# A change to a kernel

A Trainium2 kernel in raw Bass. Each change is traced through the code before it is run; then its result is given, and at the end why.

## The inputs

From the reference program:

~~~python
kernel_name = 'mk_hybrid_d1_jaxref_r8_acf71f'
_drawn_inputs = setup_inputs
def setup_inputs(seed: int=0):
    np.random.seed(seed)
    _w = jnp.asarray
    def _L0_attn_a_setup():
        import jax, jax.numpy as jnp
        import numpy as np
        import math
        D_MODEL = 128
        NUM_HEADS = 16
        key = jax.random.key(seed)
        k1, k2, k3 = jax.random.split(key, 3)
        B, S = (2, 256)
        x = jax.random.normal(k1, (B, S, D_MODEL), dtype=jnp.float32)
        W_kqv = jax.random.normal(k2, (D_MODEL, 3 * D_MODEL), dtype=jnp.float32) * (1.0 / math.sqrt(D_MODEL))
        m = jax.random.normal(k3, (NUM_HEADS, 1, 1), dtype=jnp.float32)
        return {'x': x, 'W_kqv': W_kqv, 'm': m}
    _L0_attn_a_in = _L0_attn_a_setup()
    def _L0_attn_b_setup():
        import jax, jax.numpy as jnp
        import numpy as np
        B, S, D, K = (4, 512, 128, 64)
        key = jax.random.key(seed)
        kx, kq, kk, kv, ko = jax.random.split(key, 5)
        scale = 1.0 / np.sqrt(D)
        return {'x': jax.random.normal(kx, (B, S, D), dtype=jnp.float32), 'Wq': jax.random.uniform(kq, (K, D), dtype=jnp.float32, minval=-scale, maxval=scale), 'Wk': jax.random.uniform(kk, (K, D), dtype=jnp.float32, minval=-scale, maxval=scale), 'Wv': jax.random.uniform(kv, (K, D), dtype=jnp.float32, minval=-scale, maxval=scale), 'Wo': jax.random.uniform(ko, (D, K), dtype=jnp.float32, minval=-1.0 / np.sqrt(K), maxval=1.0 / np.sqrt(K))}
    _L0_attn_b_in = _L0_attn_b_setup()
    def _L0_ffn_setup():
        import jax, jax.numpy as jnp
        import numpy as np
        D_MODEL = 128
        HIDDEN = 512
        NUM_EXPERTS = 8
        TOP_K = 2
        DEPTH = 12
        DEPTH_SCALE = 1.0 / np.sqrt(DEPTH)
        key = jax.random.key(seed)
        k_x, k_r, k_g, k_u, k_d = jax.random.split(key, 5)
        s_in = 1.0 / np.sqrt(D_MODEL)
        s_hid = 1.0 / np.sqrt(HIDDEN)
        return {'x': jax.random.normal(k_x, (2, 256, D_MODEL), dtype=jnp.float32), 'Wr': jax.random.normal(k_r, (D_MODEL, NUM_EXPERTS), dtype=jnp.float32) * s_in, 'Wg': jax.random.normal(k_g, (NUM_EXPERTS, D_MODEL, HIDDEN), dtype=jnp.float32) * s_in, 'Wu': jax.random.normal(k_u, (NUM_EXPERTS, D_MODEL, HIDDEN), dtype=jnp.float32) * s_in, 'Wd': jax.random.normal(k_d, (NUM_EXPERTS, HIDDEN, D_MODEL), dtype=jnp.float32) * s_hid}
    _L0_ffn_in = _L0_ffn_setup()
    _d = {'L0_attn_a_x': _L0_attn_a_in['x'], 'L0_attn_a_W_kqv': _L0_attn_a_in['W_kqv'], 'L0_attn_a_m': _L0_attn_a_in['m'], 'L0_attn_b_Wq': _L0_attn_b_in['Wq'], 'L0_attn_b_Wk': _L0_attn_b_in['Wk'], 'L0_attn_b_Wv': _L0_attn_b_in['Wv'], 'L0_attn_b_Wo': _L0_attn_b_in['Wo'], 'L0_ffn_Wr': _L0_ffn_in['Wr'], 'L0_ffn_Wg': _L0_ffn_in['Wg'], 'L0_ffn_Wu': _L0_ffn_in['Wu'], 'L0_ffn_Wd': _L0_ffn_in['Wd']}
    _x0 = _d['L0_attn_a_x']
    _d['L0_attn_a_x'] = jax.random.normal(jax.random.fold_in(jax.random.key(seed), 1), (4, 512, 128), dtype=_x0.dtype)
    del _x0
    return _d
def setup_inputs(seed=0):
    import zlib
    import numpy as np
    out = dict(_drawn_inputs(seed))
    spreads = {}
    factors = {}
    for name, (base, spread) in spreads.items():
        noise = np.random.default_rng([zlib.crc32(name.encode()), seed]).standard_normal(out[name].shape)
        drawn = base * np.exp(spread * noise) if base else spread * noise
        out[name] = jnp.asarray(drawn.astype(out[name].dtype))
    for name, factor in factors.items():
        out[name] = (out[name] * factor).astype(out[name].dtype)
    return out
~~~

## The kernel

This version passes the check below. Parts that the changes do not touch are left out, as marked.

~~~python
import concourse.bass as bass
from concourse import mybir
from contextlib import ExitStack
B, S, D = 4, 512, 128
P = 128
T = B * S // P
BT = S // P
H, HD = 16, 8
HG, GH = 4, 4
U = B * HG
E, HID = 8, 512
NJ = HID // P
K2 = 64
N_SLOT_TILES = (2 * B * S + E * (P - 1)) // P
ROW = D + E
NPART = 3
KROWS = 96
PROD0 = KROWS - NPART * NPART * HD
MROWS = KROWS + NPART
UC = GH * S
NEG = -1.0e30
EPS = 1e-5
SEG = [0, S, S + 384, S + 384 + 256]
PCOLS = 1280
MBANKS = [(0, 4, 0), (0, 2, 1), (2, 2, 1)] + [(a, 1, 2) for a in range(4)] + [(a, 1, 3) for a in range(4)]
NM = len(MBANKS)
XGROUPS = [(0, 2, 1, 0), (2, 2, 1, 0), (0, 2, 1, 1), (2, 2, 1, 1), (0, 4, 2, 2), (0, 4, 4, 3)]
NX = len(XGROUPS)
GROUPS_OF_KB = [2, 4, 5, 6]
def build(nc, x, wqk, wv, slopes, wq2, wk2, wv2, wo2, wr, wg, wu, wd, consts, pos_in, out):
    f32, bf16, i32 = mybir.dt.float32, mybir.dt.bfloat16, mybir.dt.int32
    ALU, ACT, AX = mybir.AluOpType, mybir.ActivationFunctionType, mybir.AxisListType
    ds = bass.ds
    ctx = ExitStack()
    with ctx:
        def sb(name, shape, dt=f32):
            return ctx.enter_context(nc.sbuf_tensor(name, shape, dt))
        def sem(name):
            return ctx.enter_context(nc.semaphore(name))
        def dram(name, shape, dt=f32):
            return nc.dram_tensor(name, shape, dt, kind="Internal").ap()
# ... lines 42 to 46 left out
        X = sb("X", [P, T, D])
        XW = sb("XW", [P, T, ROW])
        XNT = sb("XNT", [P, T * P])
        CON = sb("CON", [P, consts.shape[1]])
# ... lines 51 to 75 left out
        WQK = sb("WQK", [P, 2 * D])
        WV = sb("WV", [P, D])
# ... lines 78 to 81 left out
        WR = sb("WR", [P, E])
        WE = sb("WE", [P, 3, E * HID])
        WGU = WE[:, 0:2].rearrange("p i n -> p (i n)")
        WD = WE[:, 2]
        V = sb("V", [P, T, D])
        SCR = sb("SCR", [P, 5 * 4096], bf16)
        early = WE.rearrange("p k n -> p (k n)")
        BIAS = early[0:H, 0:5 * S].bitcast(bf16).rearrange("p (r t) -> p r t", r=10)
        POS = early[0:H, 5 * S:7 * S]
        QKR = [early[:, (7 + 2 * i) * S:(9 + 2 * i) * S].rearrange("p (a n) -> p a n", a=2) for i in range(2)]
        QKP = [early[:, (11 + 3 * g) * S:(14 + 3 * g) * S].bitcast(bf16).rearrange("p (c a n) -> p c a n", c=NPART, a=2)
# ... lines 93 to 97 left out
        QA = [sb(f"QA{i}", [MROWS, UC], bf16) for i in range(HG)]
        KA = [sb(f"KA{i}", [MROWS, UC], bf16) for i in range(HG)]
        PT = [SCR[:, 10240 * i:10240 * (i + 1)].bitcast(f32).rearrange("p (a n) -> p a n", a=GH)
              for i in range(2)]
        VU = [sb(f"VU{i}", [P, BT, GH, 32]) for i in range(2)]
# ... lines 103 to 108 left out
        OT = sb("OT", [P, S])
        rden = sb("rden", [P, BT, GH])
        NRM = [sb(f"NRM{i}", [P, BT, GH, HD]) for i in range(2)]
        PS = ctx.enter_context(nc.psum_tensor("PS", [P, 8, 512], f32))
        ld_x = [sem(f"ld_x{g}") for g in range(B)]
        ld_const, ld_wqkv, ld_small, ld_experts = sem("ld_const"), sem("ld_wqkv"), sem("ld_small"), sem("ld_experts")
        dve_chain, pool_chain, act_chain = sem("dve_chain"), sem("pool_chain"), sem("act_chain")
        ln_var, ln_centred, ln_std, ln_inverse = sem("ln_var"), sem("ln_centred"), sem("ln_std"), sem("ln_inverse")
        ln_done, ln_transposed, xnt_ready = sem("ln_done"), sem("ln_transposed"), sem("xnt_ready")
        consts_cast = sem("consts_cast")
        wq_scaled, k_ones, qk_proj, v_proj, v_copied = (
            sem("wq_scaled"), sem("k_ones"), sem("qk_proj"), sem("v_proj"), sem("v_copied"))
        part1, rest1, part2, part3 = sem("part1"), sem("rest1"), sem("part2"), sem("part3")
        parts_stored = [sem(f"parts_stored{g}") for g in range(B)]
        slopes_spread = sem("slopes_spread")
        bias_built, bias_stored, bias_loaded, slope_split = (
            sem("bias_built"), sem("bias_stored"), sem("bias_loaded"), sem("slope_split"))
        eps_ready = sem("eps_ready")
        vu_cleared = sem("vu_cleared")
        qk_loaded = [sem(f"qk_loaded{i}") for i in range(HG)]
        max_ready, max_used, st_ready, exp_done = (
            sem("max_ready"), sem("max_used"), sem("st_ready"), sem("exp_done"))
        cmax_transposed, negc_ready, cparts_ready, crows_loaded = (
            sem("cmax_transposed"), sem("negc_ready"), sem("cparts_ready"), [sem("crows_loaded0"), sem("crows_loaded1")])
        vu_ready, pv_done, ot_ready, to_ready, normed, x_added = (
            sem("vu_ready"), sem("pv_done"), sem("ot_ready"), sem("to_ready"), sem("normed"), sem("x_added"))
        std, rstd = stat[:, 0, :], stat[:, 1, :]
        def ln_stats(dve, link, LN, g):
            gs = slice(BT * g, BT * g + BT)
            for t in range(BT * g, BT * g + BT):
                last = nc.vector.bn_stats(half_stat[:, t, :], X[:, t, :])
            link(last)
            for t in range(BT * g, BT * g + BT):
                last = nc.vector.bn_aggr(mean_var[:, t, :], half_stat[:, t, :])
            last.then_inc(ln_var, 1)
            dve.wait_ge(ln_var, 4 * LN + g + 1)
            nc.vector.tensor_tensor(XW[:, gs, 0:D], X[:, gs, :], mean_var[:, gs, 0:1].to_broadcast([P, BT, D]),
                                    ALU.subtract).then_inc(ln_centred, 1)
        def ln_scale(dve, link, LN, g):
            gs = slice(BT * g, BT * g + BT)
            dve.wait_ge(ln_std, 4 * LN + g + 1)
            link(nc.vector.reciprocal(rstd[:, gs], std[:, gs]))
            dve.wait_ge(ln_centred, 4 * LN + g + 1)
            nc.vector.tensor_tensor(XW[:, gs, 0:D], XW[:, gs, 0:D], rstd[:, gs].unsqueeze(2).to_broadcast([P, BT, D]),
                                    ALU.mult).then_inc(ln_done, 1)
        def la_pool(pool):
            for g in range(2):
                gs = slice(BT * g, BT * g + BT)
                pool.wait_ge(ln_inverse, g + 1)
                pool.wait_ge(ln_centred, 12 + g + 1)
                nc.gpsimd.tensor_tensor(XW[:, gs, 0:D], XW[:, gs, 0:D],
                                        rstd[:, gs].unsqueeze(2).to_broadcast([P, BT, D]), ALU.mult).then_inc(ln_done, 1)
        def ln_scalar_std(act, LN, g):
            gs = slice(BT * g, BT * g + BT)
            act.wait_ge(ln_var, 4 * LN + g + 1)
            nc.scalar.activation(std[:, gs], mean_var[:, gs, 1], ACT.Sqrt, bias=eps[:, 0:1]).then_inc(ln_std, 1)
        def ln_scalar_copy(act, LN, g):
            act.wait_ge(ln_transposed, 4 * LN + g + 1)
            nc.scalar.activation(XNT[:, S * g:S * g + S], PS[:, g % 2, :], ACT.Copy).then_inc(xnt_ready, 1)
        def ln_tensor(pe, LN, g):
            pe.wait_ge(ln_done, 4 * LN + g + 1)
            if g >= 2:
                pe.wait_ge(xnt_ready, 4 * LN + g - 1)
            for t in range(BT):
                last = nc.tensor.transpose(PS[:, g % 2, P * t:P * t + P], XW[:, BT * g + t, 0:D], ident)
            last.then_inc(ln_transposed, 1)
# ... lines 175 to 177 left out
        OHS = sb("OHS", [P, T, E], bf16)[:, :, :]
# ... lines 179 to 182 left out
        OHLO = SCR[:, 0:4096].rearrange("p (c n) -> p c n", n=P)
        RHS = SCR[:, 4096:4096 + 6 * T * N_SLOT_TILES].rearrange("p (c k n) -> p c k n", c=2 * T, k=3)
# ... lines 185 to 196 left out
        G = [sb(f"G{i}", [P, ROW]) for i in range(4)]
# ... lines 198 to 206 left out
        def ffn_sems(f):
            names = ("onehots oh_tile oh_place xn_stored gath0 gath1 gath2 gath3 gcopied xT xt w gate up silu "
                     "h down wsel y scat0 scat1 carried y_loaded0 y_loaded1 y_loaded2 y_loaded3 out_sum pair_sum")
            return {**{n: sem(f"f{f}_{n}") for n in names.split()}, **ROUTE_SEMS}
        ROUTE_SEMS = {n: sem(n) for n in ("logits", "exp_arg", "pair_exp", "w1", "comb", "ohs", "totals", "prefix",
                                          "tokens", "gidx", "idx", "toff")}
        FS = [ffn_sems(0), ffn_sems(1)]
        DEPTH_SCALE = 12.0 ** -0.5
        NCH = 4
        def route_vector(dve, link, f):
            s = FS[f]
            m1, m2, k1, k2, dlt, w1, w2, ew = (rt[:, i, :] for i in range(8))
            def bt(a):
                return a.unsqueeze(2).to_broadcast([P, T, E])
            def be(a):
                return a.unsqueeze(1).to_broadcast([P, T, E])
            dve.wait_ge(s["logits"], f + 1)
            nc.vector.memset(y_free[:, :], 0.0).then_inc(s["y"], 1)
            LOG = PS[:, 2, 0:T * E].rearrange("p (t e) -> p t e", e=E)
# ... lines 226 to 231 left out
            link(nc.vector.reduce_max(m2, T1, AX.X))
            nc.vector.tensor_tensor(dlt, m2, m1, ALU.subtract).then_inc(s["exp_arg"], 1)
            link(nc.vector.tensor_tensor(T0, T1, bt(m2), ALU.is_ge))
            link(nc.vector.tensor_tensor(T0, T0, be(rev), ALU.mult))
# ... lines 236 to 256 left out
            C = 2 * T // NCH
# ... lines 258 to 283 left out
        def route_pool(pool, link, f):
# ... lines 285 to 292 left out
            C = 2 * T // NCH
# ... lines 294 to 299 left out
        def ffn_tensor(pe, f):
# ... lines 301 to 335 left out
            def transpose_x(q, rnd, n):
                pe.wait_ge(gath[q], 16 * (rnd + 1))
                if not isinstance(n, int) or n:
                    pe.wait_ge(s["xt"], n)
                nc.tensor.transpose(PS[:, 0, 0:P], G[q][:, 0:D], ident).then_inc(s["xT"], 1)
            def gate(par, n):
                pe.wait_ge(s["xt"], n + 1)
                pe.wait_ge(s["w"], n + 1)
                if not isinstance(n, int) or n:
                    pe.wait_ge(s["silu"], n)
                for j in range(NJ):
                    last = nc.tensor.matmul(PS[:, 1 + par, P * j:P * j + P], wcur[par][:, P * j:P * j + P],
                                            xt[par][:, :], start=True, stop=True)
                last.then_inc(s["gate"], 1)
            def up(par, n):
                if not isinstance(n, int) or n:
                    pe.wait_ge(s["h"], n)
                for j in range(NJ):
                    last = nc.tensor.matmul(PS[:, 3 + par, P * j:P * j + P], wcur[par][:, HID + P * j:HID + P * j + P],
                                            xt[par][:, :], start=True, stop=True)
                last.then_inc(s["up"], 1)
            def down(par, n, off):
                pe.wait_ge(s["h"], n + 1)
                pe.wait_ge(s["y"], n + 1)
                for j in range(NJ):
                    last = nc.tensor.matmul(PS[:, 6, 0:D], hs[par][:, P * j:P * j + P], WD[:, ds(off + P * j, P)],
                                            start=(j == 0), stop=(j == NJ - 1))
                last.then_inc(s["down"], 1)
            def tiles(r, left=None):
                for q in range(4 if left is None else left):
                    n, par, nxt = r * 4 + q, q % 2, (q + 1) % 2
                    if left is None or q + 1 < left:
                        gate(nxt, n + 1)
                    off = pe.value_load(te_off[0:1, ds(n, 1)], min_val=0, max_val=HID * (E - 1))
                    if left is None or q + 2 < left:
                        transpose_x((q + 2) % 4, r + (q + 2) // 4, n + 2)
                    if left is None or q + 1 < left:
                        up(nxt, n + 1)
                    down(par, n, off)
# ... lines 375 to 381 left out
        def ffn_scalar_route(act, f):
            s = FS[f]
            act.wait_ge(s["exp_arg"], f + 1)
            nc.scalar.activation(rt[:, 7, :], rt[:, 4, :], ACT.Exp).then_inc(s["pair_exp"], 1)
            C = 2 * T // NCH
            for c in range(NCH):
                cs = slice(C * c, C * c + C)
                act.wait_ge(s["onehots"], 2 * c + 1)
                nc.scalar.activation(RHS[:, cs, 2, :], RHS[:, cs, 0, :], ACT.Copy,
                                     scale=pcol if c < NCH // 2 else pcol2).then_inc(s["oh_place"], 1)
        def load_table(function):
            nc.scalar.activation(table_out[:, :], table_in[:, :], function)
        def ffn_scalar(act, f):
            s = FS[f]
            def xt_copy(par, n):
                act.wait_ge(s["xT"], n + 1)
                nc.scalar.activation(xt[par][:, :], PS[:, 0, 0:P], ACT.Copy).then_inc(s["xt"], 1)
            def weights(par, n):
                off = act.value_load(te_off2[0:1, ds(n, 1)], min_val=0, max_val=2 * HID * (E - 1))
                if not isinstance(n, int) or n >= 2:
                    act.wait_ge(s["up"], n - 1)
                nc.scalar.activation(wcur[par][:, :], WGU[:, ds(off, 2 * HID)], ACT.Copy).then_inc(s["w"], 1)
            def silu(par, n):
                act.wait_ge(s["gate"], n + 1)
                if not isinstance(n, int) or n >= 2:
                    act.wait_ge(s["down"], n - 1)
                nc.scalar.activation(hs[par][:, :], PS[:, 1 + par, :], ACT.Silu).then_inc(s["silu"], 1)
            def tiles(r, left=None):
                for q in range(2 if left is None else left):
                    n = r * 2 + q
                    if left is None or q + 2 < left:
                        weights(q % 2, n + 2)
                    if left is None or q + 1 < left:
                        silu((q + 1) % 2, n + 1)
                    if left is None or q + 2 < left:
                        xt_copy(q % 2, n + 2)
# ... lines 418 to 430 left out
        def ffn_vector(dve, f):
            s = FS[f]
            gath = [s["gath0"], s["gath1"], s["gath2"], s["gath3"]]
            def hprod(par, n):
                dve.wait_ge(s["silu"], n + 1)
                dve.wait_ge(s["up"], n + 1)
                nc.vector.tensor_tensor(hs[par][:, :], hs[par][:, :], PS[:, 3 + par, :], ALU.mult).then_inc(s["h"], 1)
            def weight(q, rnd, n):
                dve.wait_ge(gath[q], 16 * (rnd + 1))
                nc.vector.tensor_tensor(wsel[q % 2][:, :], G[q][:, D:ROW], tsel[:, ds(n, 1), :].rearrange("p a e -> p (a e)"),
                                        ALU.mult).then_inc(s["wsel"], 1)
                dve.wait_ge(s["wsel"], 2 * n + 1)
                nc.vector.reduce_sum(wslot[q][:, :], wsel[q % 2][:, :], AX.X).then_inc(s["wsel"], 1)
            def result(par, q, n):
                dve.wait_ge(s["down"], n + 1)
                dve.wait_ge(s["wsel"], 2 * n + 2)
                if not isinstance(n, int) or n >= 2:
                    dve.wait_ge([s["scat0"], s["scat1"]][par], (n - par) * 8)
                nc.vector.tensor_copy(scur[par][:, :], sidx[:, ds(n, 1)])
                nc.vector.tensor_scalar(ytile[par][:, :], PS[:, 6, 0:D], wslot[q][:, 0:1], None,
                                        ALU.mult).then_inc(s["y"], 1)
            def tiles(r, left=None, gathers=4):
                for q in range(4 if left is None else left):
                    n = r * 4 + q
                    if left is None or q + 2 < left:
                        weight((q + 2) % 4, r + (q + 2) // 4, n + 2)
                    if q < gathers:
                        nc.vector.tensor_copy(gcur[q][:, :], gidx[:, ds(n + 4, 1)]).then_inc(s["gcopied"], 1)
                    if left is None or q + 1 < left:
                        hprod((q + 1) % 2, n + 1)
                    result(q % 2, q, n)
# ... lines 462 to 464 left out
            tiles(0)
            groups, rest = N_SLOT_TILES // 4, N_SLOT_TILES % 4
            with dve.Fori(1, groups - 1) as r:
                tiles(r)
            tiles(groups - 1, gathers=rest)
            tiles(groups, left=rest, gathers=0)
        def carry_wait(pool, s, before):
            if not isinstance(before, int) or before:
                pool.wait_ge(s["carried"], before)
            nc.gpsimd.tensor_tensor(carrier[:, :], zeros16[:, 0:1], zeros16[:, 0:1], ALU.add).then_inc(s["carried"], 1)
        def ffn_pool(pool, f):
# ... lines 476 to 480 left out
            def gather(q, indices):
                nc.gpsimd.indirect_dma_start(G[q][:, :], None, xn_dram[f], bass.IndirectOffsetOnAxis(indices, axis=0),
                                             bounds_check=T * P - 1, oob_is_err=False).then_inc(gath[q], 16)
            def scatter(par, n, before):
                pool.wait_ge(s["y"], n + 2)
                carry_wait(pool, s, before)
                nc.gpsimd.indirect_dma_start(y_dram[f], bass.IndirectOffsetOnAxis(scur[par][:, 0:1], axis=0),
                                             ytile[par][:, :], None, bounds_check=(2 * T + 2) * P - 1,
                                             oob_is_err=True).then_inc(scat[par], 16)
            for n in range(4):
                gather(n, gidx[:, n:n + 1])
            def tiles(r, count=4, gathers=4):
                for q in range(count):
                    n = r * 4 + q
                    if q < gathers:
                        pool.wait_ge(s["xT"], n + 1)
                        pool.wait_ge(s["gcopied"], n + 1)
                        carry_wait(pool, s, 2 * n)
                        gather(q, gcur[q][:, 0:1])
                    scatter(q % 2, n, 2 * n + 1 if q < gathers else n + N_SLOT_TILES - 4)
            pool.wait_ge(s["idx"], f + 1)
            groups, rest = N_SLOT_TILES // 4, N_SLOT_TILES % 4
            tiles(0)
            with pool.Fori(1, groups - 1) as r:
                tiles(r)
            tiles(groups - 1, gathers=rest)
            tiles(groups, count=rest, gathers=0)
        def ffn_sync(sp, f):
            s = FS[f]
            sp.wait_ge(ln_done, 4 * (1 + 2 * f) + 4)
            sp.wait_ge(s["comb"], f + 1)
            sp.dma_start(xn_dram[f].rearrange("(p t) d -> p t d", p=P), XW[:, :, :]).then_inc(s["xn_stored"], 16)
            for i in range(2):
                sp.wait_ge(s[f"scat{i}"], 16 * ((N_SLOT_TILES + 1 - i) // 2))
            for g in range(B):
                for choice, Y in enumerate((Y0, Y1)):
                    y = y_dram[f][T * P * choice:T * P * (choice + 1), :].rearrange("(p t) d -> p t d", p=P)
                    sp.dma_start(Y[:, BT * g:BT * g + BT, :], y[:, BT * g:BT * g + BT, :]).then_inc(s[f"y_loaded{g}"], 16)
        def sum_outputs(dve, f, g):
            s = FS[f]
            gs = slice(BT * g, BT * g + BT)
            if g == 0:
                dve.wait_ge(s["y_loaded0"], 32)
                nc.vector.tensor_tensor(Y0[:, gs, :], Y0[:, gs, :], Y1[:, gs, :], ALU.add).then_inc(s["out_sum"], 1)
                dve.wait_ge(s["out_sum"], 1)
            else:
                dve.wait_ge(s["pair_sum"], g)
            nc.vector.tensor_tensor(X[:, gs, :], X[:, gs, :], Y0[:, gs, :], ALU.add).then_inc(s["out_sum"], 1)
            dve.wait_ge(s["out_sum"], g + 2)
        def pair_sums(pool, f):
            for g in range(1, B):
                pool.wait_ge(FS[f][f"y_loaded{g}"], 32)
                gs = slice(BT * g, BT * g + BT)
                nc.gpsimd.tensor_tensor(Y0[:, gs, :], Y0[:, gs, :], Y1[:, gs, :], ALU.add).then_inc(FS[f]["pair_sum"], 1)
        out_stored, cchain, rden_ready, ld_pos = (
            sem("out_stored"), sem("cchain"), sem("rden_ready"), sem("ld_pos"))
        block = ctx.enter_context(nc.Block())
        RN = SCR[:, 8192:10240].bitcast(f32).rearrange("p (a n) -> p a n", a=2)
        FE = SCR[:, 10240:12288].bitcast(f32).rearrange("p (a n) -> p a n", a=2)
        FQK = SCR[:, 12288:14336].bitcast(f32).rearrange("p (a n) -> p a n", a=2)
        AT = SCR[:, 14336:14336 + 2 * PCOLS].bitcast(f32)
        NT = SCR[:, 16896:16896 + 2 * S].bitcast(f32)
        V1 = sb("V1", [P, 2, BT, P])
        la = {n: sem("la_" + n) for n in ("proj", "vproj", "relu", "exp", "feat", "v", "a", "diag", "rest", "num", "nt",
                                          "fin", "den", "x")}
        def la_tensor(pe):
            def project(b):
                pe.wait_ge(xnt_ready, 8 + b + 1)
                xb = XNT[:, S * b:S * b + S]
                nc.tensor.matmul(PS[:, 2, :], WQ2[:, :, :].rearrange("p i k -> p (i k)"), xb, start=True, stop=True)
                nc.tensor.matmul(PS[:, 3, :], WK2[:, :, :].rearrange("p i k -> p (i k)"), xb, start=True,
                                 stop=True).then_inc(la["proj"], 1)
            def project_values(b):
                if b:
                    pe.wait_ge(la["v"], b)
                for t in range(BT):
                    last = nc.tensor.matmul(PS[:, 0, K2 * t:K2 * t + K2], XNT[:, S * b + P * t:S * b + P * t + P],
                                            WV2[:, :], start=True, stop=True)
                last.then_inc(la["vproj"], 1)
            def scores(b):
                pe.wait_ge(la["feat"], b + 1)
                for kb in range(BT):
                    if b or kb >= 2:
                        pe.wait_ge(la["diag"], BT * b + kb - 1)
                        if kb != 1:
                            pe.wait_ge(la["rest"], 3 * b + max(kb - 1, 0))
                    n = S - P * kb
                    nc.tensor.matmul(PS[:, 4 + kb % 2, 0:n], FQK[:, 1, P * kb:P * kb + P], FQK[:, 0, P * kb:S],
                                     start=True, stop=True).then_inc(la["a"], 1)
            def numerator(b):
                pe.wait_ge(la["v"], b + 1)
                if b:
                    pe.wait_ge(la["nt"], b)
                for kb in range(BT):
                    pe.wait_ge(la["diag"], BT * b + kb + 1)
                    pe.wait_ge(la["rest"], 3 * b + min(kb + 1, 3))
                    last = nc.tensor.matmul(PS[:, 1, P * kb:S], V1[:, b % 2, kb, :], AT[:, SEG[kb]:SEG[kb] + S - P * kb],
                                            start=(kb == 0), stop=(kb == BT - 1), skip_group_check=True)
                last.then_inc(la["num"], 1)
            def output(b):
                pe.wait_ge(la["nt"], b + 1)
                if b:
                    pe.wait_ge(la["x"], b)
                for qb in range(BT):
                    last = nc.tensor.matmul(PS[:, 6 + qb // 2, (D + 1) * (qb % 2):(D + 1) * (qb % 2 + 1)],
                                            NT[:, P * qb:P * qb + P], WO2[:, :], start=True, stop=True)
                last.then_inc(la["fin"], 1)
# ... lines 588 to 604 left out
        def la_scalar(act):
            def exponential(b):
                act.wait_ge(la["proj"], b + 1)
                nc.scalar.activation(RN, PS[:, 2:4, :], ACT.Relu, scale=-1.0).then_inc(la["relu"], 1)
                act.wait_ge(la["relu"], b + 1)
                nc.scalar.activation(FE, RN, ACT.Exp, scale=-1.0).then_inc(la["exp"], 1)
            def values(b):
                act.wait_ge(la["vproj"], b + 1)
                if b >= 2:
                    act.wait_ge(la["num"], b - 1)
                nc.scalar.activation(V1[:, b % 2, :, 0:K2], PS[:, 0, 0:BT * K2].rearrange("p (t m) -> p t m", m=K2),
                                     ACT.Copy).then_inc(la["v"], 1)
            def scores(b):
                for kb in range(BT - 1):
                    act.wait_ge(la["diag"], BT * b + kb + 1)
                    n = S - P * kb
                    nc.scalar.activation(AT[:, SEG[kb] + P:SEG[kb] + n], PS[:, 4 + kb % 2, P:n],
                                         ACT.Copy).then_inc(la["rest"], 1)
            load_table(ACT.Exp)
            exponential(0)
            ln_scalar_copy(act, 2, B - 2)
            ln_scalar_copy(act, 2, B - 1)
            values(0)
            for b in range(B):
                scores(b)
                if b + 1 < B:
                    exponential(b + 1)
                    values(b + 1)
                else:
                    ln_scalar_std(act, 3, 0)
                    ln_scalar_std(act, 3, 1)
                act.wait_ge(la["num"], b + 1)
                if b:
                    act.wait_ge(la["fin"], b)
                nc.scalar.activation(NT, PS[:, 1, :], ACT.Copy).then_inc(la["nt"], 1)
        def la_vector(dve, link):
            def features(b):
                dve.wait_ge(la["exp"], b + 1)
                nc.vector.scalar_tensor_tensor(FQK.rearrange("p a n -> p (a n)"),
                                               PS[:, 2:4, :].rearrange("p a n -> p (a n)"), 0.0,
                                               FE.rearrange("p a n -> p (a n)"), ALU.max,
                                               ALU.add).then_inc(la["feat"], 1)
# ... lines 647 to 659 left out
            def stats(b):
                dve.wait_ge(la["x"], b + 1)
                ln_stats(dve, link, 3, b)
# ... lines 663 to 687 left out
        def _(sp):
# ... lines 689 to 707 left out
            sp.wait_ge(bias_stored, 16 * 10)
            def load_operands(b, hg):
                cols = slice(UC * hg, UC * hg + UC)
                b1 = ds(b, 1)
                for i in range(NPART):
                    r0 = PROD0 + NPART * HD * i
                    sp.dma_start(QA[hg][r0:r0 + NPART * HD, :],
                                 rows_dram[b1, 0, i, :, cols].to_broadcast([NPART, HD, UC])).then_inc(qk_loaded[hg], 16)
                sp.dma_start(KA[hg][PROD0:KROWS, :],
                             rows_dram[b1, 1, :, :, cols].rearrange("o i d n -> o (i d) n")
                             .to_broadcast([NPART, NPART * HD, UC])).then_inc(qk_loaded[hg], 16)
            for g in range(B):
                sp.wait_ge(part3, g + 1)
                for a in range(2):
                    sp.dma_start(parts_dram[g, a].rearrange("i p t -> p i t"),
                                 QKP[g][:, :, a, :]).then_inc(parts_stored[g], 16)
                if g == 0:
                    for hg in range(HG):
                        for side, A in enumerate((QA, KA)):
                            loaded = crows_loaded[hg] if side == 0 and hg < 2 else bias_loaded
                            sp.dma_start(A[hg][0:PROD0, :].rearrange("r (h t) -> r h t", h=GH),
                                         bias_dram[side, :, GH * hg:GH * hg + GH, :]).then_inc(loaded, 16)
                    sp.wait_ge(parts_stored[0], 32)
                    for hg in range(3):
                        load_operands(0, hg)
# ... lines 733 to 740 left out
            def load_max(u, hg):
                sp.wait_ge(cparts_ready, u + 1)
                for i in range(NPART):
                    sp.dma_start(QA[hg][KROWS + i:KROWS + i + 1, :].rearrange("o (k t) -> o k t", t=P),
                                 cparts[hg % 2][:, i, :]).then_inc(crows_loaded[hg % 2], 16)
            def load_expert_part(b, j):
                e = b * 2 + j // 2
                if j % 2 == 0:
                    for i, w in enumerate((wg, wu)):
                        sp.dma_start(WGU[:, ds(e * (2 * HID) + HID * i, HID)],
                                     w[ds(e, 1)].rearrange("o p c -> (o p) c")).then_inc(ld_experts, 16)
                else:
                    sp.dma_start(WD[:, ds(e * HID, HID)].rearrange("p (j c) -> p j c", j=NJ),
                                 wd[ds(e, 1)].rearrange("o (j p) c -> p (o j) c", p=P)).then_inc(ld_experts, 16)
# ... lines 755 to 778 left out
        def _(pool):
            count = [0]
            def link(ins):
                count[0] += 1
                ins.then_inc(pool_chain, 1)
                pool.wait_ge(pool_chain, count[0])
# ... lines 785 to 789 left out
            link(nc.gpsimd.tensor_copy(slope_pb[:, 0:1], slope[:, :]))
            link(nc.gpsimd.tensor_tensor(slope_r[:, 0:1], slope[:, :], slope_pb[:, 0:1], ALU.subtract))
            link(nc.gpsimd.tensor_copy(slope_pb[:, 1:2], slope_r[:, 0:1]))
            link(nc.gpsimd.tensor_tensor(slope_r[:, 1:2], slope_r[:, 0:1], slope_pb[:, 1:2], ALU.subtract))
            link(nc.gpsimd.tensor_copy(slope_pb[:, 2:3], slope_r[:, 1:2]))
            nc.gpsimd.tensor_copy(slope_p[:, :], slope_pb[:, :]).then_inc(slope_split, 1)
# ... lines 796 to 798 left out
            link(nc.gpsimd.memset(zeros16[:, :], 0.0))
            for hg in range(HG):
                nc.gpsimd.memset(KA[hg][KROWS:MROWS, :], 1.0).then_inc(k_ones, 1)
            pool.wait_ge(k_ones, HG)
            for i in range(2):
                link(nc.gpsimd.memset(VU[i][:, :, :, :], 0.0))
                link(nc.gpsimd.memset(VU[i][:, :, :, HD:HD + 1], 1.0))
            link(nc.gpsimd.memset(WO2[:, :], 0.0))
            link(nc.gpsimd.memset(WO2[K2:K2 + 1, D:D + 1], 1.0))
            link(nc.gpsimd.memset(V1[:, :, :, :], 0.0))
            link(nc.gpsimd.memset(V1[:, :, :, K2:K2 + 1], 1.0))
            nc.gpsimd.memset(tok[:, :, :], 0.0).then_inc(vu_cleared, 1)
            def split_max(u, par):
                pool.wait_ge(negc_ready, u + 1)
                if not isinstance(u, int) or u >= 2:
                    pool.wait_ge(crows_loaded[par], 24 * (u - par) + 16)
                nc.gpsimd.tensor_tensor(cparts[par][:, 0, :], negc[par][:, :], zeros16[:, :],
                                        ALU.subtract).then_inc(cchain, 1)
                pool.wait_ge(cchain, 3 * u + 1)
                nc.gpsimd.tensor_tensor(negr[:, 0, :], negc[par][:, :], cparts[par][:, 0, :],
                                        ALU.subtract).then_inc(cchain, 1)
                pool.wait_ge(cchain, 3 * u + 2)
                nc.gpsimd.tensor_tensor(cparts[par][:, 1, :], negr[:, 0, :], zeros16[:, :],
                                        ALU.subtract).then_inc(cchain, 1)
                pool.wait_ge(cchain, 3 * u + 3)
                nc.gpsimd.tensor_tensor(cparts[par][:, 2, :], negr[:, 0, :], cparts[par][:, 1, :],
                                        ALU.subtract).then_inc(cparts_ready, 1)
            def unit_values(u, par, b, hg):
                pool.wait_ge(pv_done, u + 1)
                nc.gpsimd.tensor_copy(VU[par][:, :, :, 0:HD],
                                      V[:, ds(b * BT, BT), 32 * hg:32 * hg + 32]
                                      .rearrange("p t (a d) -> p t a d", a=GH)).then_inc(vu_ready, 1)
            def add_unit(u, par, b, hg):
                pool.wait_ge(normed, u + 2)
                xs = X[:, ds(b * BT, BT), 32 * hg:32 * hg + 32].rearrange("p t (a d) -> p t a d", a=GH)
                nc.gpsimd.tensor_tensor(xs, xs, NRM[par][:, :, :, :], ALU.add).then_inc(x_added, 1)
            def step(u, batch, hg, previous_batch, last=False):
                if not last:
                    split_max(u + 1, (hg + 1) % 2)
                unit_values(u, hg % 2, batch, hg)
                if previous_batch is not None:
                    add_unit(u - 1, (hg + 1) % 2, previous_batch, (hg + 3) % HG)
            nc.gpsimd.memset(carrier[:, :], 0.0).then_inc(x_added, 2)
            pool.wait_ge(v_copied, B)
            split_max(0, 0)
            step(0, 0, 0, None)
# ... lines 845 to 852 left out
                ffn_pool(pool, f)
                pair_sums(pool, f)
                if f == 0:
                    la_pool(pool)
        @block.scalar
        def _(act):
            def first_part(g):
                act.wait_ge(qk_proj, g + 1)
                nc.scalar.activation(QKP[g][:, 0], PS[:, 2 + 2 * (g % 2):4 + 2 * (g % 2), :], ACT.Copy).then_inc(part1, 1)
            def second_part(g):
                act.wait_ge(rest1, g + 1)
                nc.scalar.activation(QKP[g][:, 1], QKR[g % 2], ACT.Copy).then_inc(part2, 1)
            act.wait_ge(eps_ready, 1)
            ln_scalar_std(act, 0, 0)
            act.wait_ge(slope_split, 1)
            for i in range(NPART):
                nc.scalar.activation(BIAS[:, 2 + i, :], POS[:, 0:S], ACT.Identity, bias=slope_p[:, i:i + 1],
                                     scale=0.0).then_inc(slopes_spread, 1)
            ln_scalar_std(act, 0, 1)
            ln_scalar_copy(act, 0, 0)
            act.wait_ge(slopes_spread, NPART)
            for i in range(NPART):
                nc.scalar.activation(BIAS[:, 5 + i, :], BIAS[:, 2 + i, :], ACT.Copy,
                                     scale=-1.0).then_inc(bias_built, 1)
            ln_scalar_std(act, 0, 2)
            ln_scalar_copy(act, 0, 1)
            first_part(0)
            ln_scalar_std(act, 0, 3)
            second_part(0)
            first_part(1)
            ln_scalar_copy(act, 0, 2)
            second_part(1)
            first_part(2)
            ln_scalar_copy(act, 0, 3)
            second_part(2)
            first_part(3)
            second_part(3)
            def step(u, par, first=False):
                act.wait_ge(pv_done, u + 1)
                for k, (a0, na, per, kb) in enumerate(XGROUPS):
                    n = S - P * kb
                    act.wait_ge(st_ready, NX * u + k + 1)
                    bank = 2 + 2 * (k % 2)
                    nb = na // per
                    src = (PS[:, bank, 0:na * n].rearrange("p (a n) -> p a n", a=na) if nb == 1 else
                           PS[:, bank:bank + nb, 0:per * n] if per == 1 else
                           PS[:, bank:bank + nb, :].rearrange("p k (a n) -> p (k a) n", a=per))
                    nc.scalar.activation(PT[par][:, a0:a0 + na, SEG[kb]:SEG[kb] + n], src,
                                         ACT.Exp).then_inc(exp_done, 1)
                    if k == 3 and not first:
                        evacuate(u - 1)
            def evacuate(u):
                act.wait_ge(pv_done, u + 3)
                act.wait_ge(to_ready, u + 1)
                nc.scalar.activation(OT[:, :], PS[:, 6, :], ACT.Copy).then_inc(ot_ready, 1)
            step(0, 0, first=True)
            with act.Fori(0, B - 1) as b:
# ... lines 910 to 938 left out
        def _(pe):
            pe.wait_ge(ld_const, 16)
            def project(g):
                pe.wait_ge(xnt_ready, g + 1)
                if g >= 2:
                    pe.wait_ge(rest1, g - 1)
                xg = XNT[:, S * g:S * g + S]
                nc.tensor.matmul(PS[:, 2 + 2 * (g % 2), :], WQK[:, 0:D], xg, start=True, stop=True)
                nc.tensor.matmul(PS[:, 3 + 2 * (g % 2), :], WQK[:, D:2 * D], xg, start=True, stop=True).then_inc(qk_proj, 1)
                if g >= 2:
                    pe.wait_ge(v_copied, g - 1)
                for t in range(BT):
                    last = nc.tensor.matmul(PS[:, 6 + g % 2, P * t:P * t + P], XNT[:, S * g + P * t:S * g + P * t + P],
                                            WV[:, :], start=True, stop=True)
                last.then_inc(v_proj, 1)
            ln_tensor(pe, 0, 0)
            pe.wait_ge(wq_scaled, 1)
# ... lines 956 to 960 left out
            def max_bank(u, hg, k, index, first):
                a0, na, i = MBANKS[k]
                n = P * (i + 1)
                bank = (NM * hg + k) % 2
                if not (first and index < 2):
                    pe.wait_ge(max_used, index - 1)
                for a in range(a0, a0 + na):
                    seg = PS[:, bank, (a - a0) * n:(a - a0) * n + n]
                    nc.tensor.matmul(seg, QA[hg][0:KROWS, S * a + P * i:S * a + P * i + P],
                                     KA[hg][0:KROWS, S * a:S * a + n], start=(a == a0), stop=False,
                                     skip_group_check=True)
                diag = PS[:, bank, 0:na * n].rearrange("p (a n) -> p a n", a=na)[:, :, n - P:n]
                nc.tensor.matmul(diag, ident_b[:, :], mask_qk4[:, 0:na, :], start=False, stop=True,
                                 skip_group_check=True).then_inc(max_ready, 1)
            def transpose_max(u, par):
                pe.wait_ge(max_used, NM * (u + 1))
                if not isinstance(u, int) or u:
                    pe.wait_ge(negc_ready, u)
                if not isinstance(u, int) or u >= 2:
                    pe.wait_ge(normed, u - 1)
                nc.tensor.transpose(PS[0:GH * BT, 7, 0:P], cmax[par][:, :, :].rearrange("p a i -> p (a i)"),
                                    ident).then_inc(cmax_transposed, 1)
            def scores_t(u, hg, k):
# ... lines 984 to 997 left out
                last.then_inc(st_ready, 1)
            def values(u, par, kb):
                pe.wait_ge(exp_done, NX * u + GROUPS_OF_KB[kb] + 2)
                if kb == 0:
                    pe.wait_ge(vu_ready, u + 1)
                    pe.wait_ge(ot_ready, u + 1)
                for a in range(GH):
                    last = nc.tensor.matmul(PS[32 * a:32 * a + 32, 6, P * kb:S], VU[par][:, kb, a, :],
                                            PT[par][:, a, SEG[kb]:SEG[kb] + S - P * kb],
                                            start=(kb == 0), stop=(kb == BT - 1), skip_group_check=True)
                if kb == BT - 1:
                    last.then_inc(pv_done, 1)
            def transpose_out(u):
                pe.wait_ge(ot_ready, u + 2)
                for t in range(BT):
                    last = nc.tensor.transpose(PS[:, 7, P * t:P * t + P], OT[:, P * t:P * t + P], ident)
                last.then_inc(to_ready, 1)
            def step(u, batch, hg, lookahead=2, first=False):
                def maximum(*ks):
                    if lookahead == 2:
                        for k in ks:
                            max_bank(u + 2, (hg + 2) % HG, k, NM * (u + 2) + k, False)
                def previous(kb):
                    if not first:
                        values(u - 1, (hg + 1) % 2, kb)
                if lookahead == 2:
                    pe.wait_ge(qk_loaded[(hg + 2) % HG], 64 * (batch + (hg + 2) // HG + 1))
                maximum(0, 1)
                if lookahead >= 1:
                    transpose_max(u + 1, (hg + 1) % 2)
                pe.wait_ge(crows_loaded[hg % 2], 24 * (u - hg % 2) + 64)
                scores_t(u, hg, 0)
                maximum(2)
                scores_t(u, hg, 1)
                maximum(3)
                previous(0)
                maximum(4)
                scores_t(u, hg, 2)
                maximum(5)
                previous(1)
                maximum(6)
                scores_t(u, hg, 3)
                maximum(7)
                previous(2)
                previous(3)
                maximum(8)
                scores_t(u, hg, 4)
                maximum(9)
                scores_t(u, hg, 5)
                maximum(10)
                if not first:
                    if lookahead >= 1:
                        pe.wait_ge(negc_ready, u + 2)
                    else:
                        pe.wait_ge(normed, u)
                    transpose_out(u - 1)
            pe.wait_ge(bias_loaded, 6 * 16)
            pe.wait_ge(k_ones, HG)
            for i in range(2):
                pe.wait_ge(crows_loaded[i], 16)
            pe.wait_ge(exp_done, 2)
            for u in range(2):
                pe.wait_ge(qk_loaded[u], 64)
                for k in range(NM):
                    max_bank(u, u, k, NM * u + k, True)
                if u == 0:
                    transpose_max(0, 0)
            step(0, 0, 0, first=True)
            with pe.Fori(0, B - 1) as b:
                for j in range(1, HG + 1):
                    step(b * HG + j, b + j // HG, j % HG)
            for u in range(U - 3, U):
                step(u, B - 1, u % HG, lookahead=min(2, U - 1 - u))
            for kb in range(BT):
                values(U - 1, 1, kb)
            pe.wait_ge(normed, U)
            transpose_out(U - 1)
            for f in range(2):
                ffn_tensor(pe, f)
# ... lines 1077 to 1079 left out
        def _(dve):
            count = [0]
            def link(ins):
                count[0] += 1
                ins.then_inc(dve_chain, 1)
                dve.wait_ge(dve_chain, count[0])
            nc.vector.memset(table_in[:, :], 0.0)
            nc.vector.memset(eps[:, :], EPS).then_inc(eps_ready, 1)
            def stats(g):
                dve.wait_ge(ld_x[g], 16)
                ln_stats(dve, link, 0, g)
# ... lines 1091 to 1095 left out
            stats(3)
            dve.wait_ge(ld_const, 16)
            nc.vector.memset(ones_b[:, :], 1.0).then_inc(exp_done, 2)
            nc.vector.tensor_copy(upper_b[:, :], upper1)
            nc.vector.tensor_copy(ident_b[:, :], ident).then_inc(pv_done, 2)
            for a in range(GH):
                nc.vector.tensor_scalar(mask_kq[:, a, :], causal1, -NEG, NEG, ALU.mult, ALU.add)
            for a in range(GH):
                nc.vector.tensor_scalar(mask_qk4[:, a, :], upper1, NEG, None,
                                        ALU.mult).then_inc((normed, ot_ready, to_ready, consts_cast)[a], 1)
            def rest(g):
                dve.wait_ge(part1, g + 1)
                if g >= 2:
                    dve.wait_ge(part2, g - 1)
                nc.vector.tensor_tensor(QKR[g % 2], PS[:, 2 + 2 * (g % 2):4 + 2 * (g % 2), :], QKP[g][:, 0],
                                        ALU.subtract).then_inc(rest1, 1)
            def values(g):
                dve.wait_ge(v_proj, g + 1)
                nc.vector.tensor_copy(V[:, BT * g:BT * g + BT, :],
                                      PS[:, 6 + g % 2, :].rearrange("p (t n) -> p t n", t=BT)).then_inc(v_copied, 1)
            def third_part(g):
                dve.wait_ge(part2, g + 1)
                nc.vector.tensor_tensor(QKP[g][:, 2], QKR[g % 2], QKP[g][:, 1], ALU.subtract).then_inc(part3, 1)
            rest(0)
            ln_scale(dve, link, 0, 2)
            values(0)
            third_part(0)
            ln_scale(dve, link, 0, 3)
            for g in range(1, B):
                rest(g)
                values(g)
                third_part(g)
            def reduce(u, hg, k, index):
                a0, na, i = MBANKS[k]
                n = P * (i + 1)
                dve.wait_ge(max_ready, index + 1)
                nc.vector.reduce_max(cmax[hg % 2][:, a0:a0 + na, i],
                                     PS[:, (NM * hg + k) % 2, 0:na * n].rearrange("p (a n) -> p a n", a=na),
                                     AX.X).then_inc(max_used, 1)
            def negate(u, par):
                dve.wait_ge(cmax_transposed, u + 1)
                if not isinstance(u, int) or u:
                    dve.wait_ge(cparts_ready, u)
                nc.vector.tensor_scalar(negc[par][:, :], PS[0:GH * BT, 7, 0:P], -1.0, None,
                                        ALU.mult).then_inc(negc_ready, 1)
            def normalise(u, par):
                dve.wait_ge(to_ready, u + 2)
                o = PS[:, 7, :].rearrange("p (t a m) -> p t a m", t=BT, a=GH)
                nc.vector.reciprocal(rden[:, :, :], o[:, :, :, HD]).then_inc(rden_ready, 1)
                dve.wait_ge(rden_ready, u + 1)
                dve.wait_ge(x_added, u + 1)
                nc.vector.tensor_tensor(NRM[par][:, :, :, :].rearrange("p t a d -> p (t a) d"),
                                        PS[:, 7, :].rearrange("p (g m) -> p g m", m=32)[:, :, 0:HD],
                                        rden[:, :, :].rearrange("p t a -> p (t a)").unsqueeze(2)
                                        .to_broadcast([P, BT * GH, HD]), ALU.mult).then_inc(normed, 1)
            def step(u, hg, lookahead=2, first=False):
                for k in range(NM):
                    if lookahead == 2:
                        reduce(u + 2, (hg + 2) % HG, k, NM * (u + 2) + k)
                    if k == 1 and lookahead >= 1:
                        negate(u + 1, (hg + 1) % 2)
                if not first:
                    normalise(u - 1, (hg + 1) % 2)
# ... lines 1159 to 1193 left out
def kernel(**inputs):
# ... lines 1195 to 1203 left out
    consts = np.concatenate([
        (p == c), (c > p), (c >= p), row(128 * np.arange(T)), row(E - np.arange(E)), row(np.arange(E)),
        row(np.arange(40)), p, 2 * T * P + p, row(np.tile(np.arange(T), 2)), row(np.arange(P)),
# ... lines 1207 to 1218 left out
    args = {n: nc.dram_tensor(n, a.shape, mybir.dt.from_np(a.dtype), kind="ExternalInput").ap()
            for n, a in arrays.items()}
    args["out"] = nc.dram_tensor("out", (B, S, D), mybir.dt.float32, kind="ExternalOutput").ap()
# ... lines 1222 to 1225 left out
~~~

## The check

Each version is built for the chip and then run in the instruction-level simulator with its race detector on. The run must end, and the outputs must be finite and agree with the reference within bounds. A version can fail by a data race, a semaphore race, a deadlock, NaN or inf, wrong values, a read of memory that it has not written, or a refusal by the build. The simulator fills memory that was never written with NaN and refuses most reads of bytes that still belong to an earlier tile.

## Change 1, to the kernel above

~~~diff
--- before.py
+++ after.py
@@ -118,7 +118,8 @@
         consts_cast = sem("consts_cast")
         wq_scaled, k_ones, qk_proj, v_proj, v_copied = (
             sem("wq_scaled"), sem("k_ones"), sem("qk_proj"), sem("v_proj"), sem("v_copied"))
-        part1, rest1, part2, part3 = sem("part1"), sem("rest1"), sem("part2"), sem("part3")
+        part1, rest1, part2, part3, part3_pool = (
+            sem("part1"), sem("rest1"), sem("part2"), sem("part3"), sem("part3_pool"))
         parts_stored = [sem(f"parts_stored{g}") for g in range(B)]
         slopes_spread = sem("slopes_spread")
         bias_built, bias_stored, bias_loaded, slope_split = (
@@ -717,7 +718,10 @@
                              rows_dram[b1, 1, :, :, cols].rearrange("o i d n -> o (i d) n")
                              .to_broadcast([NPART, NPART * HD, UC])).then_inc(qk_loaded[hg], 16)
             for g in range(B):
-                sp.wait_ge(part3, g + 1)
+                if g < 2:
+                    sp.wait_ge(part3, g + 1)
+                else:
+                    sp.wait_ge(part3_pool, g - 1)
                 for a in range(2):
                     sp.dma_start(parts_dram[g, a].rearrange("i p t -> p i t"),
                                  QKP[g][:, :, a, :]).then_inc(parts_stored[g], 16)
@@ -808,6 +812,9 @@
             link(nc.gpsimd.memset(V1[:, :, :, :], 0.0))
             link(nc.gpsimd.memset(V1[:, :, :, K2:K2 + 1], 1.0))
             nc.gpsimd.memset(tok[:, :, :], 0.0).then_inc(vu_cleared, 1)
+            for g in range(2, B):
+                pool.wait_ge(part2, g + 1)
+                nc.gpsimd.tensor_tensor(QKP[g][:, 2], QKR[g % 2], QKP[g][:, 1], ALU.subtract).then_inc(part3_pool, 1)
             def split_max(u, par):
                 pool.wait_ge(negc_ready, u + 1)
                 if not isinstance(u, int) or u >= 2:
@@ -862,6 +869,10 @@
             def second_part(g):
                 act.wait_ge(rest1, g + 1)
                 nc.scalar.activation(QKP[g][:, 1], QKR[g % 2], ACT.Copy).then_inc(part2, 1)
+            def values(g):
+                act.wait_ge(v_proj, g + 1)
+                nc.scalar.activation(V[:, BT * g:BT * g + BT, :], PS[:, 6 + g % 2, :].rearrange("p (t n) -> p t n", t=BT),
+                                     ACT.Copy).then_inc(v_copied, 1)
             act.wait_ge(eps_ready, 1)
             ln_scalar_std(act, 0, 0)
             act.wait_ge(slope_split, 1)
@@ -881,12 +892,16 @@
             second_part(0)
             first_part(1)
             ln_scalar_copy(act, 0, 2)
+            values(0)
             second_part(1)
             first_part(2)
             ln_scalar_copy(act, 0, 3)
+            values(1)
             second_part(2)
             first_part(3)
+            values(2)
             second_part(3)
+            values(3)
             def step(u, par, first=False):
                 act.wait_ge(pv_done, u + 1)
                 for k, (a0, na, per, kb) in enumerate(XGROUPS):
@@ -1105,26 +1120,19 @@
                                         ALU.mult).then_inc((normed, ot_ready, to_ready, consts_cast)[a], 1)
             def rest(g):
                 dve.wait_ge(part1, g + 1)
-                if g >= 2:
-                    dve.wait_ge(part2, g - 1)
                 nc.vector.tensor_tensor(QKR[g % 2], PS[:, 2 + 2 * (g % 2):4 + 2 * (g % 2), :], QKP[g][:, 0],
                                         ALU.subtract).then_inc(rest1, 1)
-            def values(g):
-                dve.wait_ge(v_proj, g + 1)
-                nc.vector.tensor_copy(V[:, BT * g:BT * g + BT, :],
-                                      PS[:, 6 + g % 2, :].rearrange("p (t n) -> p t n", t=BT)).then_inc(v_copied, 1)
             def third_part(g):
                 dve.wait_ge(part2, g + 1)
                 nc.vector.tensor_tensor(QKP[g][:, 2], QKR[g % 2], QKP[g][:, 1], ALU.subtract).then_inc(part3, 1)
             rest(0)
             ln_scale(dve, link, 0, 2)
-            values(0)
             third_part(0)
             ln_scale(dve, link, 0, 3)
-            for g in range(1, B):
-                rest(g)
-                values(g)
-                third_part(g)
+            rest(1)
+            third_part(1)
+            rest(2)
+            rest(3)
             def reduce(u, hg, k, index):
                 a0, na, i = MBANKS[k]
                 n = P * (i + 1)
~~~

### Trace

1. Hunks in diff order.
 - Semaphores: `part3_pool` is added beside `part3`.
 - Sync: for g = 0, 1 the wait stays `part3 >= g+1`; for g = 2, 3 it is `part3_pool >= g-1`, that is 1 and 2. Stores read `QKP[g]`.
 - Pool: after the `vu_cleared` memset, for g = 2, 3: wait `part2 >= g+1`, write `QKP[g][:, 2]` from `QKR[g % 2]` and `QKP[g][:, 1]`, increment `part3_pool`.
 - Scalar: a new `values(g)` copies PSUM bank `6 + g % 2` to `V` and increments `v_copied`. It is placed after `ln_scalar_copy(act, 0, 2)`, after `ln_scalar_copy(act, 0, 3)`, after `first_part(3)` and after `second_part(3)`.
 - Vector: `rest` loses `part2 >= g-1`; `values` is gone; `third_part` runs for g = 0, 1 only; `rest(2)` and `rest(3)` run back to back.

2. Does `rest(2)` overwrite `QKR[0]` too early? Its readers for g = 0 are `second_part(0)` on Scalar (`part2` = 1) and `third_part(0)` on Vector. Vector runs `third_part(0)`, which waits `part2 >= 1`, before `rest(2)`, so the dropped wait of 1 is already met. For `rest(3)` and `QKR[1]`, `third_part(1)` waits `part2 >= 2`, and the dropped wait was 2. Both buffers are covered.

3. Does Pool read finished operands? At g = 2 it waits `part2 >= 3`. Only Scalar increments `part2`, in order, so 3 means `second_part(2)` is complete, and that waited `rest1 >= 3`, so `QKR[0]` holds `rest(2)`. At g = 3 the value is 4 and `QKR[1]` holds `rest(3)`. No printed `rest` writes either buffer afterwards. All operands are SBUF, legal for GpSimd. `QKP[g][:, 2]` is written only there, and the store waits `part3_pool` 1 or 2. A single incrementer, here Pool's compute instructions in order, makes each value unambiguous. The store also reads parts 0 and 1; part 1 is ordered through `part2`, part 0 through `part1`, `rest1` and `second_part`.

4. Is the `early` region still safe before expert weights land on it? Sync no longer waits `part3 >= 4`, but before the g = 3 store it has passed `part3 >= 2` and `part3_pool >= 2`, which covers every reader of `QKR` and every writer of the third parts. The calls of `load_expert_part` are in lines left out; nothing printed there depends on `part3` reaching 4.

5. Can the new order hang? Scalar's `values(0)` needs `v_proj` 1 from `project(0)`, which needs `xnt_ready` 1, already given. `first_part(2)` needs `project(2)`, which needs `rest1 >= 1`. The value matmuls of `project(2)` need `v_copied >= 1`, given by `values(0)` before it. `values(1)` needs `v_proj` 2, free of waits on copies. `first_part(3)` needs `project(3)`, whose start needs `rest1 >= 2` and `xnt_ready` 4, both earlier than it. Its value matmuls need `v_copied >= 2`, from `values(1)`. `values(2)` needs `v_proj` 3 and `values(3)` needs 4. On Vector, `rest(2)` needs `part1` 3 and `rest(3)` needs `part1` 4; neither needs a later Scalar step. Pool blocks on `part2`, which does not depend on later Pool work. Tensor's exact interleaving (lines 956 to 960) is left out; the printed waits contain no cycle.

6. Banks 6 and 7 during projection: `project(2)` overwrites bank 6 after `v_copied >= 1`, `project(3)` overwrites bank 7 after `v_copied >= 2`. Now these values come from Scalar in order 0, 1, so the reuse inside the projection is ordered. The read of `V` by `unit_values` follows Pool's `pool.wait_ge(v_copied, B)`.

7. Moving `values` off Vector also removes implicit orderings: anything ordered after Vector's later work used to follow the copies out of banks 6 and 7. The next users must be listed. Bank 6 is next written by Tensor `values(0, ...)` at kb = 0, with `pe.wait_ge(vu_ready, u + 1)`. `vu_ready` 1 comes from `unit_values`, after `v_copied >= 4`. Bank 6 is therefore ordered after `values(2)`, and after `values(3)` too.

8. Bank 7: who writes it next? `transpose_max(0, 0)` does: `nc.tensor.transpose(PS[0:GH * BT, 7, 0:P], ...)`, partitions 0 to 15, columns 0 to 127. `values(3)` reads bank `6 + 3 % 2` = 7, all 128 partitions, 512 columns. Same bytes, two engines. Which wait puts the read first? For u = 0 the only wait inside is `pe.wait_ge(max_used, NM * (u + 1))` = 11, since the `negc_ready` and `normed` waits are skipped.

9. Does `max_used` 11 imply `values(3)`? Its increments come from Vector's `reduce`, after `rest(3)` on the queue. Vector's last wait on Scalar before that is `part1 >= 4`, from `first_part(3)`. Scalar's program after it is `values(2)`, `second_part(3)`, `values(3)`: all later than the increment Vector saw. The reduces wait only on `max_ready` from Tensor. In the earlier version the bank 7 copy was on Vector ahead of every `reduce`, so 11 covered it; now it does not.

10. Do Tensor's other waits before `transpose_max(0, 0)` supply the order?
 - `bias_loaded >= 96` and `crows_loaded[i] >= 16`: the loads are issued in Sync's g == 0 branch, after `part3 >= 1`.
 - `k_ones`: Pool memsets before the new Pool loop.
 - `exp_done >= 2`: the printed increment of 2 is on Vector's early `ones_b` memset; Scalar's `step` adds only later.
 - `qk_loaded[0] >= 64`: `load_operands(0, 0)` in the same g == 0 branch, after `parts_stored[0] >= 32`, batch 0 only.
 - Earlier on Tensor, `project(3)` waits `v_copied >= 2`, not 4.
 None reaches `v_copied` 4 or any Scalar step after `first_part(3)`. The first printed `v_copied >= 4` is Pool's, feeding `split_max(0, 0)`, which itself needs `negc_ready` 1 and hence follows this transpose.

11. Does queue order on Tensor close it? The `project(3)` matmuls into bank 7 precede the transpose, but Scalar's read is a different engine with only `v_proj >= 4` in front of it. Scalar may sit in `second_part(3)`, a copy of 1024 elements per partition, while Tensor and Vector run the eleven maxima. The maxima are probably longer than the two Scalar operations, so the values may survive in practice, yet that is timing only. The Trainium skill says PSUM must be guarded by bank and quadrant, and names TensorE writes against ScalarE reads as a collision; here even the bytes overlap.

12. Remaining places. Banks 0 and 1 for `max_bank` follow `xnt_ready` 4 through `project(3)`. Banks 2 to 5 were last read by `first_part(3)` and `rest(3)`, both ahead of the reduces. These stay ordered.

13. Weighing: handshakes for `QKR`, `QKP`, `part3_pool` and `V` hold, and no cycle is seen. The fault is the unordered pair of Scalar's `values(3)` read of bank 7 and Tensor's `transpose_max(0, 0)` write. It is absent from the happens-before graph on every schedule, so a race detector that works from ordering should report it. The residual doubt is lines 956 to 960, or a detector that needs actual overlap. Forecast: a data race.

Verdict before the run: it fails with a data race (chance of passing: 13 in 100).

### Result

The version failed with a data race.

~~~text
PsumBankConflict: PSUM bank conflict (core 0): PE WRITE(PS) and the earlier Activation READ(PS) both use PSUM bank 7, partitions 0-31, and nothing orders them: the earlier instruction is Activation instruction #26 and engine PE is only synchronized with Activation instructions through #23.
Prior Instruction I-1160 : ACT Activation wait:S[v_proj]>=4 out=[dt.float32@V_set+1536:[[2048, 128], [1, 512]]] in=[dt.float32@PS_set+3584:[[4096, 128], [1, 512]], 0, 1, 0] func=ActivationFunctionType.Copy  update:S[v_copied]++1
Current Instruction I-1925 :  PE Matmult wait:S[max_used]>=11 out=[dt.float32@PS_set+3584:[[4096, 16], [1, 128]]] in=[dt.float32@CON_set:[[786, 128], [1, 128]], dt.float32@cmax0_set:[[16, 128], [1, 16]]] start_tensor_calc=True stop_tensor_calc=True is_transpose=True tile_size=(128, 32) tile_position=(0, 0)  update:S[cmax_transposed]++1
~~~

## Trying a fix

Steps 8 to 10 found this fault: Activation #26 is `values(3)` reading bank 7, I-1925 is `transpose_max(0, 0)` behind `max_used` 11, and PE knows Activation only through #23, `first_part(3)`. The transpose needs `v_copied >= B` directly before it.

~~~diff
--- before.py
+++ after.py
@@ -1077,4 +1077,5 @@
                     max_bank(u, u, k, NM * u + k, True)
                 if u == 0:
+                    pe.wait_ge(v_copied, B)
                     transpose_max(0, 0)
             step(0, 0, 0, first=True)
~~~

Only Scalar increments `v_copied`, in order, so 4 means `values(3)` has finished its read of bank 7 before the transpose. No cycle is seen: `values(3)` needs `v_proj` 4, and `second_part(3)` needs `rest1` 4, both ahead of any maximum. Bank 6 is covered by `vu_ready`. The remaining risk is a second fault hidden by this one, perhaps around the left-out lines or the Pool reads of `QKR`; it looks small. Chance of passing: 90 in 100.

The patched version passed the check.

The run confirms that the missing order of `values(3)` before `transpose_max(0, 0)` was the only fault the check met; the patched version was not run on a chip. The wait cures the fault and keeps the change whole. It gives up the overlap of `values(3)` with that transpose, which was never safe, and with Tensor's work behind the transpose; unit 0's maxima may still overlap the copy. No other printed place needs mending.

## Why change 1 failed

A TensorE write and a ScalarE read in one PSUM bank and quadrant at once raise a collision error, and the reader mostly gets wrong data, as the Trainium skill states. Before the change Vector's queue protected the bank: its copy stood ahead of every `reduce`, so `max_used` covered it. The values on a chip could thus be wrong when the two overlap; the version was not run on a chip.

The trace in hindsight. Step 12 is wrong in a detail: `first_part(3)` and `rest(3)` read banks 4 and 5 only, and banks 2 and 3 were last read by `first_part(2)` and `rest(2)`. Those also stand ahead of the reduces, so its conclusion holds.

Steps 8 and 9 decided the case, and they hold; step 10's search of Tensor's other waits agrees with the message.

The result settles both doubts of step 13: the lines left out of Tensor's program supply no order, and the detector reports the missing order. Step 11's remark that the maxima are "probably longer" was a guess about time, not tested by the result, and the finding did not rest on it. The patched version shows that no other fault meets the check: the `QKR`, `part3_pool` and bank 6 handshakes stand unchanged there.

To carry over. When a PSUM evacuation moves to another engine, find the next access to each bank by any other engine and check that waits and queue order put it after the copy; an order that came only through the old engine's queue is gone.
